# A change to a kernel

A Trainium2 kernel in raw Bass. Each change is traced through the code before it is run; then its result is given, and at the end why.

## The inputs

From the reference program:

~~~python
kernel_name = 'mk_gnn_resnorm_d1_gnn_r64_c692fb'
_drawn_inputs = setup_inputs
def setup_inputs(seed: int=0):
    np.random.seed(seed)
    _w = jnp.asarray
    def _rec_inputs():
        import jax
        import jax.numpy as jnp
        _gk = jax.random.key(seed)
        x = -0.000202 + 1 * jax.random.normal(jax.random.fold_in(_gk, 1), (50000, 64), jnp.float32)
        src = jax.random.randint(jax.random.fold_in(_gk, 2), (25000,), 0, 50000, jnp.int32)
        dst = jnp.minimum((50000 * jax.random.uniform(jax.random.fold_in(_gk, 3), (25000,)) ** 2.0).astype(jnp.int32), 49999)
        _o = jnp.argsort(dst, stable=True)
        src = src[_o]
        dst = dst[_o]
        edge_attr_64 = -6.74381e-05 + 0.999835 * jax.random.normal(jax.random.fold_in(_gk, 12), (25000, 64), jnp.float32)
        edge_type_10 = jax.random.randint(jax.random.fold_in(_gk, 13), (25000,), 0, 10, jnp.int32)
        return (x, src, dst, edge_attr_64, edge_type_10)
    x, src, dst, edge_attr_64, edge_type_10 = _rec_inputs()
    def _L0_gnn_setup():
        import jax, jax.numpy as jnp
        import numpy as np
        NEG_SLOPE = 0.01
        N_NODES = 100000
        N_EDGES = 1250000
        N_REL = 10
        D = 64
        key = jax.random.key(seed)
        ks = jax.random.split(key, 8)
        return {'nfeat': jax.random.normal(ks[0], (N_NODES, D), dtype=jnp.float32), 'efeat': jax.random.normal(ks[1], (N_EDGES, D), dtype=jnp.float32), 'relation_weight': jax.random.normal(ks[2], (N_REL, D, D), dtype=jnp.float32) * (1.0 / np.sqrt(D)), 'res_fc_w': jax.random.normal(ks[3], (D, D), dtype=jnp.float32) * (1.0 / np.sqrt(D)), 'res_fc2_w': jax.random.normal(ks[4], (D, D), dtype=jnp.float32) * (1.0 / np.sqrt(D)), 'src': jax.random.randint(ks[5], (N_EDGES,), 0, N_NODES, dtype=jnp.int32), 'dst': jnp.sort(jax.random.randint(ks[6], (N_EDGES,), 0, N_NODES, dtype=jnp.int32)), 'etype': jax.random.randint(ks[7], (N_EDGES,), 0, N_REL, dtype=jnp.int32)}
    _L0_gnn_all = _L0_gnn_setup()
    _L0_gnn_in = {k: v for k, v in _L0_gnn_all.items() if k in ('relation_weight', 'res_fc_w', 'res_fc2_w')}
    del _L0_gnn_all
    return {'x': x, 'src': src, 'dst': dst, 'edge_attr_64': edge_attr_64, 'edge_type_10': edge_type_10, 'L0_gnn_relation_weight': _L0_gnn_in['relation_weight'], 'L0_gnn_res_fc_w': _L0_gnn_in['res_fc_w'], 'L0_gnn_res_fc2_w': _L0_gnn_in['res_fc2_w']}
def setup_inputs(seed=0):
    import zlib
    import numpy as np
    out = dict(_drawn_inputs(seed))
    spreads = {}
    factors = {}
    for name, (base, spread) in spreads.items():
        noise = np.random.default_rng([zlib.crc32(name.encode()), seed]).standard_normal(out[name].shape)
        drawn = base * np.exp(spread * noise) if base else spread * noise
        out[name] = jnp.asarray(drawn.astype(out[name].dtype))
    for name, factor in factors.items():
        out[name] = (out[name] * factor).astype(out[name].dtype)
    return out
~~~

## The kernel

This version passes the check below. Parts that the changes do not touch are left out, as marked.

~~~python
from contextlib import ExitStack
import concourse.bass as bass
from concourse import mybir
ALU = mybir.AluOpType
ACT = mybir.ActivationFunctionType
AX = mybir.AxisListType
F32 = mybir.dt.float32
I32 = mybir.dt.int32
U8 = mybir.dt.uint8
P = 128
DMA = 16
COLS = 8
QUAD = 4
# ... lines 14 to 16 left out
SLOPE = 0.01
EPS = 1e-5
RX = 13
RT = 2
RM = 4
RE = 3
RS = 4
RI = 4
# ... lines 25 to 28 left out
def wait(eng, sem, value):
    if value > 0:
        eng.wait_ge(sem, value)
def gnn_resnorm(nc, x, src, dst, eattr, etype, relw, resw, resw2, out):
    N, D = x.shape
# ... lines 34 to 36 left out
    NS = -(-T // COLS)
# ... lines 38 to 45 left out
    def cols(s):
        return min(COLS, T - s * COLS)
    def groups(s):
        return cols(s) // QUAD
    G_BEFORE = [0]
    for s in range(NS):
        G_BEFORE.append(G_BEFORE[-1] + groups(s))
    Q_BEFORE = [2 * n for n in G_BEFORE]
# ... lines 54 to 58 left out
    for s in range(-1, LAST + 1):
        for d in tiles(s)[0:1]:
            TR_DENSE[d], tr_uses = tr_uses, tr_uses + 1
        if 0 <= s - 2 < NS:
            for g in range(groups(s - 2)):
# ... lines 64 to 69 left out
    def columns(s):
        return [(j, side) for side in range(2) for j in range(cols(s)) if not (s in ROW_BLOCKS and (j, side) == (cols(s) - 1, 1))]
# ... lines 72 to 77 left out
    with ExitStack() as ctx:
        def sb(name, shape, dt=F32):
            return ctx.enter_context(nc.sbuf_tensor(name, shape, dt))
        def ps(name, shape):
            return ctx.enter_context(nc.psum_tensor(name, shape, F32))
        def sem(name):
            return ctx.enter_context(nc.semaphore(name))
        def sems(name, n):
            return [sem(f"{name}{i}") for i in range(n)]
        ident = sb("ident", [P, P])
        before = sb("before", [P, P])
        ones2 = sb("ones2", [P, 2])
        eps_t = sb("eps_t", [P, 1])
        w_rel = sb("w_rel", [P, R, D])
# ... lines 92 to 97 stand in the diff
        type_f = sb("type_f", [P, T])
        type_T = sb("type_T", [P, 2, P])
        dst_f0 = sb("dst_f0", [P, T + 1])
        dst_f = sb("dst_f", [P, T + 1])
        same = sb("same", [P, T])
        start = sb("start", [P, T])
        row_i = sb("row_i", [P, T], I32)
        inf_f = sb("inf_f", [P, T + 1])
# ... lines 106 to 113 left out
        xsd = sb("xsd", [P, RX, COLS, 2, D])
# ... lines 115 to 126 left out
        rd = sb("rd", [P, 2, 512])
        sqd = sb("sqd", [P, 2, 512])
        zd = sb("zd", [P, RZ, 512])
        zsd = sb("zsd", [P, DR])
        o_t = sb("o_t", [P, RO, 512])
        ssq = sb("ssq", [P, 2, 4, COLS])
        sd = sb("sd", [P, 2, 4, COLS])
        rstd = sb("rstd", [P, 2, 4, COLS])
# ... lines 135 to 141 stand in the diff
        sqf = sb("sqf", [P, COLS, D])
        out_r = sb("out_r", [P, RW, COLS, D])
        msk = sb("msk", [P, P])
        off = sb("off", [P, P])
        xfix = sb("xfix", [P, D])
        es_end = sb("es_end", [P, D])
        out_fix = sb("out_fix", [P, D])
        xT_ps = ps("xT_ps", [P, COLS * P])
        t_ps = ps("t_ps", [P, 512])
        h_ps = ps("h_ps", [P, 512])
# ... lines 152 to 158 stand in the diff
            sem("next_set"), sem("resT"), sem("typeT_done"), sem("typeT_out"), sem("typ_saved"))
        dst_cast, dst_masked, last_done, setup_w, setup_t, setup_d, setup_m = (
            sem("dst_cast"), sem("dst_masked"), sem("last_done"), sem("setup_w"), sem("setup_t"), sem("setup_d"), sem("setup_m"))
        gathered = sems("gathered", RX)
        rows_in, ids_in = sems("rows_in", len(ROW_BLOCKS)), sem("ids_in")
        at_done = sem("at_done")
        typ_in = sems("typ_in", RT)
        e_in = sems("e_in", RE)
# ... lines 167 to 169 left out
        scattered = sems("scattered", RW)
        xT_done, masked, quad_done, eadd_done = sem("xT_done"), sem("masked"), sem("quad_done"), sem("eadd_done")
        tanh_done, prod_done, att_done, max_done = sem("tanh_done"), sem("prod_done"), sem("att_done"), sem("max_done")
        sub_done, delta_done, exp_done, wx_done = sem("sub_done"), sem("delta_done"), sem("exp_done"), sem("wx_done")
        chain_done, den_done, frec_done = sem("chain_done"), sem("den_done"), sem("frec_done")
        tr_in, tr_out, y_done, relu_done = sem("tr_in"), sem("tr_out"), sem("y_done"), sem("relu_done")
        zadd_done, zsum_done, zmid_done, dsq_done, dred_done = (
# ... lines 177 to 185 stand in the diff
            if d < ND - 1:
                return [(0, P)]
            return [(0, PL0), (PL0, PL)] if 0 < PL0 < PL else [(0, PL)]
        def x_need(d):
            return (turn(d, RI) + len(x_parts(d)) - 1) * DMA
        def o_need(k):
            mine = [d for d in range(ND) if d % RO == k]
            return sum(len(x_parts(d)) for d in mine) * DMA
        def pe_marks():
# ... lines 195 to 198 left out
            for s in range(-1, LAST + 1):
                main, e, f, d = 0 <= s < NS, s - 1, s - 2, tiles(s)
                quarters = 2 * groups(f) if 0 <= f < NS else 0
# ... lines 202 to 204 left out
                def multiplied(k):
                    if len(d) > k:
                        mark(y_done, d[k] + 1, 16)
                def quads(first, last):
                    if main:
                        for r in range(first, last):
                            mark(quad_done, s * R + r + 1, 16)
                def paired(q):
                    if quarters > q:
                        mark(y12_done, Q_BEFORE[f] + q + 1, 8)
                turned(0)
                if main:
                    mark(eadd_done, s + 1, 2 * cols(s))
                if 0 <= e < NS:
                    mark(att_done, e + 1, 2 * cols(e))
                multiplied(0)
                quads(0, 4)
                if quarters > 0:
                    mark(tr_in, TR_PAIR[f, 0] + 1, 8)
                quads(4, 5)
                if quarters > 2:
                    mark(tr_in, TR_PAIR[f, 1] + 1, 8)
                quads(5, 6)
# ... lines 228 to 241 stand in the diff
                ends[s] = work[0]
            return marks, ends
        block = ctx.enter_context(nc.Block())
        @block.sync
        def _(sp):
            def table(dram, tile, done):
                rows = dram[0:(P - 1) * T].rearrange("(p c) -> p c", c=T)
# ... lines 249 to 277 left out
            def load_typ(s):
                if not 0 <= s < NS:
                    return
                wait(sp, masked, (s - RT + 1) * R)
                n = cols(s) * P
# ... lines 283 to 287 left out
            def load_e(s):
                if not 0 <= s < NS:
                    return
                wait(sp, eadd_done, s - RE + 1)
                c0, n = s * COLS, cols(s)
# ... lines 293 to 298 left out
            def store_hist(e):
                sp.wait_ge(chain_done, C_BEFORE[e + 1])
                sp.dma_start(hist.rearrange("(p c) f -> p c f", c=T)[:, e * COLS:e * COLS + cols(e), :],
                             es[:, e % RS, 0:cols(e), :]).then_inc(hist_stored[e % RS], DMA)
            x_bytes = x.rearrange("n f -> (n f)").bitcast(U8)
            ROW = D * 4
            def load_ids(k):
                c = ROW_BLOCKS[k] * COLS + cols(ROW_BLOCKS[k]) - 1
# ... lines 307 to 310 left out
            def rows_at(n):
# ... lines 312 to 314 left out
                s, j = ROW_BLOCKS[k], cols(ROW_BLOCKS[k]) - 1
                if part == 0:
                    sp.wait_ge(at_done, 1)
                    wait(sp, z2_done, s - RX + 1)
# ... lines 319 to 321 left out
                for i in range(CHUNK):
                    at = sp.snap(ids[i], donate=True, min_val=0, max_val=(N - 1) * ROW)
                    sp.dma_start(xsd[p0 + i:p0 + i + 1, s % RX, j, 1, :].bitcast(U8),
# ... lines 325 to 357 left out
        def _(pool):
# ... lines 359 to 373 left out
            def gather(s):
                wait(pool, z2_done, s - RX + 1)
                for k, (j, side) in enumerate(columns(s)):
# ... lines 377 to 380 left out
                    pool.indirect_dma_start(
                        xsd[:, s % RX, j, side, :], None, x[:, :],
                        bass.IndirectOffsetOnAxis(ap=ends_i[:, side, c:c + 1], axis=0),
                    ).then_inc(gathered[s % RX], DMA)
# ... lines 385 to 395 left out
            def scatter(s):
                pool.wait_ge(fmul_done, s + 1)
                for j in range(cols(s)):
# ... lines 399 to 418 left out
            for k in range(RW):
                pool.wait_ge(scattered[k], sum(cols(s) for s in range(k, NS, RW)) * DMA)
            pool.wait_ge(fix_out, DMA)
        @block.tensor
        def _(pe):
            pe.wait_ge(ident_done, 1)
            pe.wait_ge(w_in, 5 * DMA)
            pe.transpose(s_ps[:, 0:D], res_rows[:, 0:2 * D], ident[0:D, 0:D])
            pe.transpose(s_ps[:, D:2 * D], res_rows[:, D:3 * D], ident[0:D, 0:D]).then_inc(resT, 1)
            pe.wait_ge(setup_t, 2 if T % COLS else 1)
            pe.transpose(y_ps[:, 0:P], type_f[:, 0:P], ident[:, :])
            pe.transpose(y_ps[0:T - P, P:2 * P], type_f[:, P:T], ident[:, :]).then_inc(typeT_done, 1)
# ... lines 431 to 437 stand in the diff
                    pe.wait_ge(rows_in[ROW_BLOCKS.index(s)], P * DMA)
                wait(pe, masked, s * R)
                half = cols(s) // 2
                for j in range(cols(s)):
                    k = j % 2 * half + j // 2
                    mm = pe.transpose(xT_ps[:, k * P:(k + 1) * P], xsd[:, s % RX, j, :, :].rearrange("p a f -> p (a f)"),
                                      ident[:, :])
                mm.then_inc(xT_done, 1)
            def scores(e):
# ... lines 447 to 453 stand in the diff
                    mm = pe.matmul(s_ps[:, b + 2 * i:b + 2 * i + 2], prod[:, i * P:(i + 1) * P], ones2[:, :],
                                   start=True, stop=True)
                mm.then_inc(att_done, 1)
            def add_edges(s):
                pe.wait_ge(e_in[s % RE], E_NEED[s])
                wait(pe, tanh_done, s)
                half = cols(s) // 2
                for i in range(half):
                    mm = pe.matmul(h_ps[:, i * P:(i + 1) * P], ea[:, s % RE, 2 * i:2 * i + 2, :].rearrange("p h f -> p (h f)"),
                                   ident[:, :], start=(i == 0), stop=False, skip_group_check=True)
                mm.then_inc(eadd_done, 1)
            def quad(s, r):
                pe.wait_ge(masked, s * R + r + 1)
                if r == 0:
                    wait(pe, prod_done, s)
                b = (s * R + r) % RM
                n = cols(s) // 2 * P
                for h in range(2):
                    pe.matmul(t_ps[h * D:(h + 1) * D, 0:n], w_rel[0:D, r, :], xm[0:D, b, h * n:(h + 1) * n],
                              start=(r == 0), stop=(r == R - 1), skip_group_check=True)
                    mm = pe.matmul(h_ps[(1 - h) * D:(2 - h) * D, 0:n], w_rel[D:P, r, :], xm[D:P, b, (1 - h) * n:(2 - h) * n],
                                   start=False, stop=(r == R - 1), skip_group_check=True)
                mm.then_inc(quad_done, 1)
            def dense_turn(d):
                pe.wait_ge(x_loaded[d % RI], x_need(d))
                wait(pe, tr_out, TR_DENSE[d])
                for j in range(4):
                    mm = pe.transpose(tr_ps[:, j * P:(j + 1) * P], x_in[:, d % RI, j * P:(j + 1) * P], ident[:, :])
                mm.then_inc(tr_in, 1)
            def dense_y(d):
                pe.wait_ge(tr_out, TR_DENSE[d] + 1)
                wait(pe, zadd_done, d)
                for j in range(4):
                    mm = pe.matmul(y_ps[:, j * 2 * P:(j + 1) * 2 * P], dT[:, d % 2, j * P:(j + 1) * P],
                                   bd_cat.rearrange("p k f -> p (k f)"), start=True, stop=True)
                mm.then_inc(y_done, 1)
            def pair_turn(f, g):
                pe.wait_ge(uw_done, f + 1)
                wait(pe, tr_out, TR_PAIR[f, g])
                for j in range(QUAD):
                    mm = pe.transpose(tr_ps[:, j * P:(j + 1) * P], uw[:, g * QUAD + j, :, :].rearrange("p k f -> p (k f)"),
                                      ident[:, :])
# ... lines 496 to 507 stand in the diff
            for s in range(-1, LAST + 1):
                main, e, f = 0 <= s < NS, s - 1, s - 2
                D0, D1, D2 = (n if n in tiles(s) else None for n in (3 * s + 3, 3 * s + 4, 3 * s + 5))
                quarters = 2 * groups(f) if 0 <= f < NS else 0
                if D0 is not None:
                    dense_turn(D0)
                if main:
# ... lines 515 to 517 left out
                if D0 is not None:
                    dense_y(D0)
                if main:
                    quad(s, 0)
                if main:
                    quad(s, 1)
                if main:
                    quad(s, 2)
                if main:
                    quad(s, 3)
                if quarters > 0:
                    pair_turn(f, 0)
                if main:
                    quad(s, 4)
                if quarters > 2:
                    pair_turn(f, 1)
                if main:
                    quad(s, 5)
                if quarters > 0:
                    pair_y(f, 0)
                if D1 is not None:
# ... lines 539 to 563 stand in the diff
                    pe.wait_ge(fx_v, 9)
                    pe.wait_ge(chain_done, T)
                    pe.wait_ge(den_done, NS)
                    pe.matmul(xT_ps[:, 0:D], off[:, :], es[:, (NS - 1) % RS, cols(NS - 1) - 1, :], start=True, stop=True)
# ... lines 568 to 573 stand in the diff
                    pe.wait_ge(fx_act, 3)
                    pe.matmul(xT_ps[:, 0:P], msk[:, :], bd_both[:, :], start=True, stop=True).then_inc(fx_pe, 1)
                if main:
                    quad(s, 9)
                if 0 <= s + 1 < NS:
                    turn_in(s + 1)
        @block.scalar
        def _(act):
            def tanh(e):
                n = cols(e) // 2 * P
                act.wait_ge(quad_done, (e + 1) * R)
                wait(act, prod_done, e)
                act.activation(g_t[:, 0:n], h_ps[:, 0:n], ACT.Tanh).then_inc(tanh_done, 1)
            def dense_copy(d):
                act.wait_ge(tr_in, TR_DENSE[d] + 1)
                wait(act, zadd_done, d - 1)
                act.copy(dT[:, d % 2, :], tr_ps[:, :]).then_inc(tr_out, 1)
            def dense_relu(d):
                act.wait_ge(y_done, d + 1)
                wait(act, zadd_done, d - 1)
                act.activation(rd[:, d % 2, :].rearrange("p (j f) -> p j f", j=4),
                               y_ps.rearrange("p (j k f) -> p j k f", j=4, k=2)[:, :, 0, :], ACT.Relu,
                               scale=1.0 - SLOPE).then_inc(relu_done, 1)
            def dense_square(d):
                act.wait_ge(zmid_done, d + 1)
                wait(act, dred_done, d - 1)
                act.activation(sqd[:, d % 2, :], zd[:, d % RZ, :], ACT.Square).then_inc(dsq_done, 1)
            def dense_norm(d):
                s = d // 3
                act.wait_ge(rec_done, s + 1)
                wait(act, o_stored[d % RO], d // RO * DMA)
# ... lines 605 to 608 left out
            def weights(e):
                act.wait_ge(delta_done, e + 1)
                wait(act, den_done, e - 1)
                act.activation(wd[:, e % 2, :, 0:cols(e)], delta[:, e % 2, :, 0:cols(e)], ACT.Exp).then_inc(exp_done, 1)
            def weigh(e, g):
                act.wait_ge(exp_done, e + 1)
                wait(act, chain_done, C_BEFORE[e])
                for j in range(g * QUAD, (g + 1) * QUAD):
                    ins = act.activation(wx[:, j, :], xsd[:, e % RX, j, 0, :], ACT.Copy, scale=wd[:, e % 2, 0, j:j + 1])
                ins.then_inc(wx_done, 1)
            def heads(f, g):
                act.wait_ge(frec_done, f + 1)
                wait(act, uw_done, f)
                for j in range(g * QUAD, (g + 1) * QUAD):
                    ins = act.activation(h_t[:, j, :], es[:, f % RS, j, :], ACT.Copy, scale=rs[:, f % 2, j:j + 1])
                ins.then_inc(h_done, 1)
            def pair_copy(f, g):
                act.wait_ge(tr_in, TR_PAIR[f, g] + 1)
                if f > 0:
                    act.wait_ge(y12_done, min(Q_BEFORE[f - 1] + 2 * g + 2, Q_BEFORE[f]))
# ... lines 629 to 637 stand in the diff
                wait(act, rec_done, s - 1)
                act.activation(sd[:, s % 2, :, :], ssq[:, s % 2, :, :], ACT.Sqrt, scale=1.0 / D, bias=eps_t[:, 0:1]).then_inc(sqrt_done, 1)
                act.activation(fix[:, 15:16], eps_t[:, 0:1], ACT.Exp)
            def final_square(f):
                act.wait_ge(fsub_done, f + 1)
                wait(act, red2_done, f)
                act.activation(sqf[:, 0:cols(f), :], zcf[:, f % 2, 0:cols(f), :], ACT.Square).then_inc(fsq_done, 1)
            def final_out(f, s):
                act.wait_ge(rec_done, s + 1)
                if f >= RW:
                    act.wait_ge(scattered[f % RW], sum(cols(n) for n in range(f % RW, f, RW)) * DMA)
                for j in range(cols(f)):
# ... lines 650 to 652 left out
            for s in range(-1, LAST + 1):
                e, f, l, o = s - 1, s - 2, s - 3, s - 4
                D0, D1, D2 = (n if n in tiles(s) else None for n in (3 * s + 3, 3 * s + 4, 3 * s + 5))
                DP = 3 * s + 2 if 3 * s + 2 in tiles(s - 1) else None
                quarters, done = 2 * groups(f) if 0 <= f < NS else 0, tiles(s - 1)
                if 0 <= e < NS:
                    tanh(e)
                if s == 0:
                    act.wait_ge(xT_done, 1)
                    act.copy(xfix[:, :], xsd[:, 0, 0, 1, :]).then_inc(xfix_done, 1)
                if D0 is not None:
                    dense_copy(D0)
                if 0 <= f < NS:
                    for g in range(groups(f)):
# ... lines 667 to 669 left out
                if D0 is not None:
                    dense_relu(D0)
# ... lines 672 to 674 left out
                if DP is not None:
# ... lines 676 to 678 left out
                if quarters > 0:
                    pair_copy(f, 0)
                if 0 <= e < NS and groups(e) > 1:
                    weigh(e, 1)
                if quarters > 2:
# ... lines 684 to 686 left out
                if quarters > 0:
                    pair_out(f, 0)
                if D1 is not None:
                    dense_copy(D1)
                for n in done[0:1]:
                    dense_norm(n)
                if quarters > 1:
                    pair_out(f, 1)
                if D0 is not None:
                    dense_square(D0)
                if 0 <= l < NS:
                    final_square(l)
                if D1 is not None:
                    dense_relu(D1)
                if quarters > 2:
                    pair_out(f, 2)
                if D2 is not None:
                    dense_copy(D2)
                for n in done[1:2]:
                    dense_norm(n)
                if quarters > 3:
                    pair_out(f, 3)
                if D1 is not None:
                    dense_square(D1)
# ... lines 711 to 714 left out
                if s == NS + 2:
                    act.wait_ge(fx_pe, 4)
                    act.copy(msk[:, :], xT_ps[:, 512:512 + P]).then_inc(fx_act, 1)
                    act.wait_ge(fx_pe, 5)
                    act.copy(off[:, :], xT_ps[:, 0:P]).then_inc(fx_act, 1)
                if D2 is not None:
                    dense_relu(D2)
# ... lines 722 to 726 left out
                if 0 <= o < NS and s >= NS:
                    final_out(o, s)
        @block.vector
        def _(v):
            v.memset(ident[:, :], 0.0).then_inc(consts, 1)
            v.memset(before[:, :], 1.0).then_inc(consts, 1)
            v.memset(next_i[:, :], FAR).then_inc(next_set, 1)
# ... lines 734 to 739 stand in the diff
            v.memset(es[:, RS - 1, COLS - 1, :], 0.0)
            v.memset(m_all[:, 0:1], 0.0)
            v.memset(s_all[:, 0:1], 0.0)
            v.memset(start[:, 0:1], -BIG)
            v.memset(inf_f[:, T:T + 1], 0.0)
            v.wait_ge(setup_m, 1)
            v.memset(ones2[0:D, 0:1], 1.0)
            v.memset(ones2[D:P, 1:2], 1.0).then_inc(setup_m, 1)
            v.wait_ge(type_in, 4 * DMA)
            for c0, s_n, half in [(0, T // COLS, COLS // 2), (T // COLS * COLS, 1, T % COLS // 2)]:
                if half:
                    c1 = c0 + s_n * 2 * half
# ... lines 752 to 763 stand in the diff
            v.tensor_copy(type_T[0:T - P, 1, :], y_ps[0:T - P, P:2 * P]).then_inc(typeT_out, 1)
            v.wait_ge(dst_in, 4 * DMA)
            v.wait_ge(next_in, 2 * DMA)
            v.tensor_copy(dst_f0[:, 0:T], ends_i[:, 1, :]).then_inc(dst_cast, 1)
            v.tensor_copy(dst_f0[:, T:T + 1], next_i[:, 0:1]).then_inc(dst_cast, 1)
            def masks_of_ends():
                v.wait_ge(last_done, 1)
                v.wait_ge(before_done, 1)
                v.wait_ge(dst_cast, 2)
                v.scalar_tensor_tensor(msk[:, :], y_ps[:, 512:512 + P], dst_f0[:, 0:1], before[:, :], ALU.is_equal, ALU.mult).then_inc(setup_m, 1)
                v.wait_ge(setup_m, 3)
                v.tensor_scalar(off[:, :], msk[:, :], -1.0, NONE, ALU.add, ALU.mult).then_inc(setup_m, 1)
            def tables():
# ... lines 777 to 782 left out
                v.tensor_scalar(start[:, 1:T], same[:, 0:T - 1], -1.0, BIG, ALU.add, ALU.mult).then_inc(setup_d, 1)
            def rows():
                v.wait_ge(setup_d, 2)
                v.tensor_tensor(scr[:, :], same[:, :], inf_f[:, 0:T], ALU.add).then_inc(setup_d, 1)
                v.tensor_tensor(sel[:, :], inf_f[:, 0:T], same[:, :], ALU.mult).then_inc(setup_d, 1)
                v.wait_ge(setup_d, 5)
                v.scalar_tensor_tensor(row_i[:, :], scr[:, :], float(FAR), dst_f[:, 0:T], ALU.mult, ALU.add)
                v.tensor_reduce(fix[:, 0:1], sel[:, :], AX.X, ALU.add)
                v.tensor_reduce(fix[:, 1:2], inf_f[:, 0:T], AX.X, ALU.add).then_inc(setup_d, 1)
# ... lines 792 to 795 left out
                v.tensor_tensor(fix_i[:, 0:1], fix[:, 1:2], pbase[:, :], ALU.add)
                v.wait_ge(setup_d, 7)
                v.tensor_scalar(fix[:, 3:4], fix[:, 2:3], 1.0, float(FAR), ALU.add, ALU.mult).then_inc(setup_d, 1)
                v.wait_ge(setup_d, 8)
                v.tensor_tensor(fix_i[:, 1:2], fix[:, 3:4], dst_f[:, 0:1], ALU.add).then_inc(setup_d, 1)
            def mask(s, r):
                n = cols(s) * P
# ... lines 803 to 805 left out
                wait(v, quad_done, s * R + r + 1 - RM)
                v.scalar_tensor_tensor(xm[:, (s * R + r) % RM, 0:n], typ[:, s % RT, 0:n], float(r), xT_ps[:, 0:n],
                                       ALU.is_equal, ALU.mult).then_inc(masked, 1)
            def product(e):
                n = cols(e) // 2 * P
                v.wait_ge(tanh_done, e + 1)
                wait(v, att_done, e)
                v.tensor_tensor(prod[:, 0:n], t_ps[:, 0:n], g_t[:, 0:n], ALU.mult).then_inc(prod_done, 1)
            def score_max(e):
                c, n = e * COLS, cols(e)
# ... lines 816 to 819 left out
                wait(v, max_done, e)
                v.tensor_tensor_scan(m_all[:, c + 1:c + 1 + n], start[:, c:c + n], s_ps[:, b:b + n],
                                     m_all[:, c:c + 1], ALU.add, ALU.max).then_inc(max_done, 1)
            def differences(e):
                c, n = e * COLS, cols(e)
                b = (e % 2) * COLS
                v.wait_ge(max_done, e + 1)
                wait(v, exp_done, e - 1)
                v.tensor_tensor(delta[:, e % 2, 1, 0:n], m_all[:, c:c + n], m_all[:, c + 1:c + 1 + n], ALU.subtract).then_inc(sub_done, 1)
                v.tensor_tensor(delta[:, e % 2, 0, 0:n], s_ps[:, b:b + n], m_all[:, c + 1:c + 1 + n], ALU.subtract)
            def restarts(e):
                c, n = e * COLS, cols(e)
                v.wait_ge(sub_done, e + 1)
                v.tensor_tensor(delta[:, e % 2, 1, 0:n], delta[:, e % 2, 1, 0:n], start[:, c:c + n], ALU.add).then_inc(delta_done, 1)
            def sum_one(e, j):
                if j >= cols(e):
# ... lines 836 to 838 left out
                wait(v, chain_done, c)
# ... lines 840 to 843 left out
                v.scalar_tensor_tensor(es[:, e % RS, j, :], old, wd[:, e % 2, 1, j:j + 1], wx[:, j, :],
                                       ALU.mult, ALU.add).then_inc(chain_done, 1)
            def sums(e):
                c, n = e * COLS, cols(e)
                v.wait_ge(exp_done, e + 1)
                wait(v, den_done, e)
                v.tensor_tensor_scan(s_all[:, c + 1:c + 1 + n], wd[:, e % 2, 1, 0:n], wd[:, e % 2, 0, 0:n],
                                     s_all[:, c:c + 1], ALU.mult, ALU.add).then_inc(den_done, 1)
            def inverse(e):
                c, n = e * COLS, cols(e)
# ... lines 854 to 857 left out
            def dense_add(d):
                v.wait_ge(relu_done, d + 1)
                wait(v, dmul_done, d - RZ + 1)
                v.tensor_tensor(zd[:, d % RZ, :].rearrange("p (j f) -> p j f", j=4), rd[:, d % 2, :].rearrange("p (j f) -> p j f", j=4),
                                y_ps.rearrange("p (j k f) -> p j k f", j=4, k=2)[:, :, 1, :], ALU.add).then_inc(zadd_done, 1)
            def dense_total(d):
                v.wait_ge(zadd_done, d + 1)
                v.tensor_reduce(zsd[:, :], zd[:, d % RZ, :].rearrange("p (j f) -> p j f", f=D), AX.X, ALU.add).then_inc(zsum_done, 1)
            def dense_centre(d):
                v.wait_ge(zsum_done, d + 1)
                z = zd[:, d % RZ, :].rearrange("p (j f) -> p j f", f=D)
                v.scalar_tensor_tensor(z, zsd[:, :].unsqueeze(2).to_broadcast([P, DR, D]), -1.0 / D, z, ALU.mult, ALU.add).then_inc(zmid_done, 1)
            def dense_sum(d):
                v.wait_ge(dsq_done, d + 1)
                wait(v, sqrt_done, d // 3 - 1)
                v.tensor_reduce(ssq[:, d // 3 % 2, d % 3, :], sqd[:, d % 2, :].rearrange("p (j f) -> p j f", f=D), AX.X,
                                ALU.add).then_inc(dred_done, 1)
            def inverse_roots(s):
                v.wait_ge(sqrt_done, s + 1)
                wait(v, fmul_done, s - 5)
                wait(v, dmul_done, min(ND, 3 * (s - 1)))
                v.reciprocal(rstd[:, s % 2, :, :], sd[:, s % 2, :, :]).then_inc(rec_done, 1)
            def pair(f):
                n = cols(f)
                xd = xsd[:, f % RX, 0:n, 1, :]
                v.wait_ge(h_done, G_BEFORE[f + 1])
                if f > 0:
# ... lines 885 to 902 stand in the diff
                v.wait_ge(z2_done, f + 1)
                v.tensor_reduce(zs[:, 0:n], zf[:, 0:n, :], AX.X, ALU.add).then_inc(fsum_done, 1)
            def final_centre(f):
                n = cols(f)
                v.wait_ge(fsum_done, f + 1)
                wait(v, fmul_done, f - 1)
                v.scalar_tensor_tensor(zcf[:, f % 2, 0:n, :], zs[:, 0:n].unsqueeze(2).to_broadcast([P, n, D]), -1.0 / D,
                                       zf[:, 0:n, :], ALU.mult, ALU.add).then_inc(fsub_done, 1)
            def final_squares(f):
                n = cols(f)
                v.wait_ge(fsq_done, f + 1)
                wait(v, sqrt_done, f + 3)
                v.tensor_reduce(ssq[:, f % 2, 3, 0:n], sqf[:, 0:n, :], AX.X, ALU.add).then_inc(red2_done, 1)
            masks_of_ends()
            for s in range(-1, LAST + 1):
                main, e, f, l = 0 <= s < NS, s - 1, s - 2, s - 3
# ... lines 919 to 924 stand in the diff
                    tables()
                if main:
                    mask(s, 0)
                if main:
                    mask(s, 1)
                if on:
                    score_max(e)
                if main:
                    mask(s, 2)
                if on:
                    differences(e)
                if main:
                    mask(s, 3)
                if on:
                    restarts(e)
                if ending:
                    pair(f)
                if DP is not None:
                    dense_centre(DP)
                if main:
                    mask(s, 4)
                if main:
                    mask(s, 5)
                if DP is not None:
                    dense_sum(DP)
                if D0 is not None:
                    dense_add(D0)
                if on:
                    sum_one(e, 0)
                    sum_one(e, 1)
                if main:
                    mask(s, 6)
                if on:
                    sum_one(e, 2)
                    sum_one(e, 3)
                if D0 is not None:
                    dense_total(D0)
                if late:
# ... lines 963 to 970 stand in the diff
                if main:
                    mask(s, 8)
                if D0 is not None:
                    dense_centre(D0)
                if late:
# ... lines 976 to 988 stand in the diff
                    final_squares(l)
                if on:
                    sums(e)
                if s == 0:
                    v.wait_ge(ids_in, 2 * len(ROW_BLOCKS) * DMA)
                    v.tensor_scalar(row_ids[:, :, :], row_ids[:, :, :], float(4 * D), None, ALU.mult).then_inc(at_done, 1)
                if s == 2:
# ... lines 996 to 1010 stand in the diff
                    v.wait_ge(fx_v, 1)
                    v.tensor_reduce(fix[:, 2:3], scr[:, :], AX.X, ALU.add).then_inc(fx_v, 1)
                    v.wait_ge(fx_pe, 1)
                    v.tensor_tensor(before[:, :], xT_ps[:, 0:P], msk[:, :], ALU.mult).then_inc(fx_v, 1)
                    v.wait_ge(fx_v, 3)
                    v.tensor_tensor(off[:, :], before[:, :], off[:, :], ALU.add).then_inc(fx_v, 1)
                    v.wait_ge(fx_v, 4)
                    v.tensor_reduce(fix[:, 3:4], off[:, :], AX.X, ALU.max).then_inc(fx_v, 1)
# ... lines 1019 to 1021 left out
                    v.tensor_scalar(fix[:, 5:6], fix[:, 4:5], -1.0, None, ALU.mult).then_inc(fx_v, 1)
                if D1 is not None:
                    dense_sum(D1)
                if s == NS + 1:
                    v.wait_ge(fx_act, 2)
                    v.tensor_tensor(msk[:, :], before[:, :], msk[:, :], ALU.mult).then_inc(fx_v, 1)
                    v.wait_ge(fx_pe, 2)
                    v.tensor_copy(off[:, :], xT_ps[:, 512:512 + P]).then_inc(fx_v, 1)
                    v.tensor_tensor(scr[:, :], sel[:, :], s_all[:, 1:T + 1], ALU.mult).then_inc(fx_v, 1)
                    v.wait_ge(fx_v, 10)
                    v.tensor_reduce(fix[:, 7:8], scr[:, :], AX.X, ALU.add).then_inc(fx_v, 1)
                    v.wait_ge(fx_v, 11)
                    v.wait_ge(fx_pe, 3)
                    v.scalar_tensor_tensor(fix[:, 8:9], fix[:, 7:8], fix[:, 6:7], xT_ps[:, D:D + 1], ALU.mult, ALU.add).then_inc(fx_v, 1)
# ... lines 1036 to 1038 left out
                    v.scalar_tensor_tensor(before[:, 0:D], es_end[:, :], fix[:, 6:7], xT_ps[:, 0:D], ALU.mult, ALU.add).then_inc(fx_v, 1)
                    v.wait_ge(fx_v, 13)
                    v.tensor_scalar(es_end[:, :], before[:, 0:D], fix[:, 9:10], None, ALU.mult).then_inc(fx_v, 1)
                    v.wait_ge(fx_v, 14)
                    v.wait_ge(xfix_done, 1)
                    v.tensor_tensor(before[:, 0:D], es_end[:, :], xfix[:, :], ALU.add)
                    v.tensor_tensor(before[:, D:2 * D], es_end[:, :], xfix[:, :], ALU.mult).then_inc(fx_v, 1)
                if s == NS + 2:
                    v.wait_ge(fx_act, 4)
                    v.scalar_tensor_tensor(off[:, :], off[:, :], SLOPE, off[:, :], ALU.mult, ALU.max).then_inc(fx_v, 1)
                    v.wait_ge(fx_v, 16)
                    v.tensor_tensor(before[:, 0:D], off[:, 0:D], off[:, D:2 * D], ALU.add).then_inc(fx_v, 1)
                    v.wait_ge(fx_v, 17)
                    v.tensor_tensor(es_end[:, :], before[:, 0:D], xfix[:, :], ALU.add).then_inc(fx_v, 1)
                    v.wait_ge(fx_v, 18)
                    v.tensor_reduce(fix[:, 13:14], es_end[:, :], AX.X, ALU.add).then_inc(fx_v, 1)
                    v.wait_ge(fx_v, 19)
                    v.scalar_tensor_tensor(before[:, D:2 * D], fix[:, 13:14].to_broadcast([P, D]), -1.0 / D, es_end[:, :],
                                           ALU.mult, ALU.add).then_inc(fx_v, 1)
                    v.wait_ge(fx_v, 20)
                    v.scalar_tensor_tensor(off[:, 0:D], before[:, D:2 * D], 1.0, before[:, D:2 * D], ALU.mult, ALU.mult,
# ... lines 1060 to 1063 left out
                if D2 is not None:
                    dense_add(D2)
# ... lines 1066 to 1079 left out
~~~

## The check

Each version is built for the chip and then run in the instruction-level simulator with its race detector on. The run must end, and the outputs must be finite and agree with the reference within bounds. A version can fail by a data race, a semaphore race, a deadlock, NaN or inf, wrong values, a read of memory that it has not written, or a refusal by the build. The simulator fills memory that was never written with NaN and refuses most reads of bytes that still belong to an earlier tile.

## Change 1, to the kernel above

~~~diff
--- before.py
+++ after.py
@@ -92,6 +92,7 @@
         res_rows = sb("res_rows", [D, 3 * D])
         bd_cat = sb("bd_cat", [P, 2, P])
         bd_both = sb("bd_both", [P, P])
+        bd_sum = sb("bd_sum", [P, 3, D])
         ends_i = sb("ends_i", [P, 2, T], I32)
         next_i = sb("next_i", [P, 2], I32)
         type_i = sb("type_i", [P, T], I32)
@@ -135,7 +136,8 @@
         h_t = sb("h_t", [P, COLS, D])
         uw = sb("uw", [P, COLS, 2, D])
         uwT = sb("uwT", [P, 2, 512])
-        l12 = sb("l12", [P, COLS, 2, D])
+        r1 = sb("r1", [P, COLS, D])
+        r12 = sb("r12", [P, COLS, D])
         zf = sb("zf", [P, COLS, D])
         zs = sb("zs", [P, COLS])
         zcf = sb("zcf", [P, 2, COLS, D])
@@ -152,7 +154,7 @@
         tr_ps = ps("tr_ps", [P, 512])
         y_ps = ps("y_ps", [P, 1024])
         s_ps = ps("s_ps", [P, 512])
-        YQ = 256
+        YQ, YW = 128, 3 * D
         consts, ident_done, before_done, pbase_done = sem("consts"), sem("ident_done"), sem("before_done"), sem("pbase_done")
         src_in, dst_in, far_set, type_in, next_in, w_in = sem("src_in"), sem("dst_in"), sem("far_set"), sem("type_in"), sem("next_in"), sem("w_in")
         next_set, resT, typeT_done, typeT_out, typ_saved = (
@@ -177,9 +179,11 @@
             sem("zadd_done"), sem("zsum_done"), sem("zmid_done"), sem("dsq_done"), sem("dred_done"))
         sqrt_done, rec_done, dmul_done = sem("sqrt_done"), sem("rec_done"), sem("dmul_done")
         h_done, uw_done, y12_done, pf_done = sem("h_done"), sem("uw_done"), sem("y12_done"), sem("pf_done")
-        l_done, z1_done, z2_done, fsum_done, fsub_done = sem("l_done"), sem("z1_done"), sem("z2_done"), sem("fsum_done"), sem("fsub_done")
+        r12_done, zlin_done, z2_done, fsum_done, fsub_done = sem("r12_done"), sem("zlin_done"), sem("z2_done"), sem("fsum_done"), sem("fsub_done")
         fsq_done, red2_done, fmul_done, xfix_done = sem("fsq_done"), sem("red2_done"), sem("fmul_done"), sem("xfix_done")
         fx_pe, fx_v, fx_act, end_in, fix_out = sem("fx_pe"), sem("fx_v"), sem("fx_act"), sem("end_in"), sem("fix_out")
+        def y_part(k):
+            return s_ps[:, YQ:YQ + 2 * YW].rearrange("p (j k f) -> p j k f", j=2, k=3)[:, :, k, :]
         def turn(n, ring):
             return n // ring + 1
         def x_parts(d):
@@ -228,14 +232,14 @@
                 paired(0)
                 turned(1)
                 quads(6, 7)
+                multiplied(1)
                 paired(1)
-                multiplied(1)
                 quads(7, 8)
-                paired(2)
                 turned(2)
                 quads(8, 9)
+                paired(2)
+                multiplied(2)
                 paired(3)
-                multiplied(2)
                 quads(9, 10)
                 if 0 <= s + 1 < NS:
                     mark(xT_done, s + 2, 2 * cols(s + 1))
@@ -431,7 +435,7 @@
             pe.wait_ge(dst_cast, 2)
             pe.matmul(y_ps[:, 512:512 + P], dst_f0[:, T - 1:T].to_broadcast([P, P]), ident[:, :],
                       start=True, stop=True).then_inc(last_done, 1)
-            pe.wait_ge(setup_w, 7)
+            pe.wait_ge(setup_w, 12)
             def turn_in(s):
                 pe.wait_ge(gathered[s % RX], sum(len(columns(n)) for n in range(s % RX, s + 1, RX)) * DMA)
                 if s in ROW_BLOCKS:
@@ -447,7 +451,7 @@
                 pe.wait_ge(prod_done, e + 1)
                 wait(pe, delta_done, e)
                 if e >= 2:
-                    pe.wait_ge(pf_done, Q_BEFORE[e - 1])
+                    pe.wait_ge(zlin_done, Q_BEFORE[e - 1])
                 half = cols(e) // 2
                 b = (e % 2) * COLS
                 for i in range(half):
@@ -496,12 +500,12 @@
                 mm.then_inc(tr_in, 1)
             def pair_y(f, q):
                 pe.wait_ge(tr_out, TR_PAIR[f, q // 2] + 1)
-                wait(pe, pf_done, Q_BEFORE[f] + q)
+                wait(pe, zlin_done, Q_BEFORE[f] + q)
                 wait(pe, delta_done, min(f + 2, NS))
                 for j in range(2):
                     k = (q % 2) * 2 + j
-                    mm = pe.matmul(s_ps[:, YQ + j * P:YQ + (j + 1) * P], uwT[:, q // 2, k * P:(k + 1) * P], bd_both[:, :],
-                                   start=True, stop=True)
+                    mm = pe.matmul(s_ps[:, YQ + j * YW:YQ + (j + 1) * YW], uwT[:, q // 2, k * P:(k + 1) * P],
+                                   bd_sum.rearrange("p k f -> p (k f)"), start=True, stop=True)
                 mm.then_inc(y12_done, 1)
             pe.wait_ge(typeT_out, 2)
             pe.wait_ge(setup_m, 3)
@@ -539,25 +543,23 @@
                     dense_turn(D1)
                 if main:
                     quad(s, 6)
+                if D1 is not None:
+                    dense_y(D1)
                 if quarters > 1:
                     pair_y(f, 1)
-                if D1 is not None:
-                    dense_y(D1)
                 if main:
                     quad(s, 7)
+                if D2 is not None:
+                    dense_turn(D2)
+                if main:
+                    quad(s, 8)
                 if quarters > 2:
                     pair_y(f, 2)
-                if D2 is not None:
-                    dense_turn(D2)
-                if main:
-                    quad(s, 8)
                 if s == NS:
                     pe.wait_ge(max_done, NS)
                     pe.wait_ge(masked, NS * R)
                     pe.matmul(xT_ps[:, 0:P], m_all[:, T:T + 1].to_broadcast([P, P]), ident[:, :],
                               start=True, stop=True).then_inc(fx_pe, 1)
-                if quarters > 3:
-                    pair_y(f, 3)
                 if s == NS + 1:
                     pe.wait_ge(fx_v, 8)
                     pe.transpose(xT_ps[:, 512:512 + P], msk[:, :], ident[:, :]).then_inc(fx_pe, 1)
@@ -568,6 +570,8 @@
                     pe.matmul(xT_ps[:, D:D + 1], off[:, :], s_all[:, T:T + 1], start=True, stop=True).then_inc(fx_pe, 1)
                 if D2 is not None:
                     dense_y(D2)
+                if quarters > 3:
+                    pair_y(f, 3)
                 if s == NS + 2:
                     pe.wait_ge(fx_v, 15)
                     pe.transpose(xT_ps[:, 512:512 + P], before[:, :], ident[:, :]).then_inc(fx_pe, 1)
@@ -629,9 +633,8 @@
                 act.copy(uwT[:, g, :], tr_ps[:, :]).then_inc(tr_out, 1)
             def pair_out(f, q):
                 act.wait_ge(y12_done, Q_BEFORE[f] + q + 1)
-                wait(act, z1_done, f)
-                act.copy(l12[:, 2 * q:2 * q + 2, :, :],
-                         s_ps[:, YQ:YQ + 2 * P].rearrange("p (j k f) -> p j k f", j=2, k=2)).then_inc(pf_done, 1)
+                wait(act, r12_done, Q_BEFORE[f])
+                act.activation(r1[:, 2 * q:2 * q + 2, :], y_part(0), ACT.Relu).then_inc(pf_done, 1)
             def roots(s):
                 wait(act, dred_done, min(ND, 3 * s + 3))
                 wait(act, red2_done, min(NS, s - 3))
@@ -734,6 +737,7 @@
             v.memset(dst_f[:, :], 0.0).then_inc(far_set, 1)
             v.memset(bd_cat[:, 0, :], 0.0).then_inc(setup_w, 1)
             v.memset(bd_both[:, :], 0.0).then_inc(setup_w, 1)
+            v.memset(bd_sum[:, :, :], 0.0).then_inc(setup_w, 1)
             v.memset(ones2[:, :], 0.0).then_inc(setup_m, 1)
             v.memset(ssq[:, :, :, :], 1.0)
             v.memset(eps_t[:, :], EPS)
@@ -752,12 +756,14 @@
                     v.tensor_copy(type_f[:, c0:c1].rearrange("p (s h i) -> p s i h", h=2, i=half),
                                   type_i[:, c0:c1].rearrange("p (s i h) -> p s i h", h=2, i=half)).then_inc(setup_t, 1)
             v.wait_ge(resT, 1)
-            v.wait_ge(setup_w, 2)
+            v.wait_ge(setup_w, 3)
             for h in range(2):
                 q = slice(h * D, (h + 1) * D)
                 v.tensor_copy(bd_cat[q, 0, q], s_ps[q, 0:D]).then_inc(setup_w, 1)
                 v.tensor_copy(bd_both[q, q], s_ps[q, D:2 * D]).then_inc(setup_w, 1)
-            v.wait_ge(setup_w, 6)
+                v.tensor_scalar(bd_sum[q, h, :], s_ps[q, D:2 * D], 1.0 - SLOPE, None, ALU.mult).then_inc(setup_w, 1)
+                v.tensor_scalar(bd_sum[q, 2, :], s_ps[q, D:2 * D], SLOPE, None, ALU.mult).then_inc(setup_w, 1)
+            v.wait_ge(setup_w, 11)
             v.scalar_tensor_tensor(bd_cat[:, 1, :], bd_cat[:, 0, :], SLOPE, ident[:, :], ALU.mult, ALU.add).then_inc(setup_w, 1)
             v.wait_ge(typeT_done, 1)
             v.tensor_copy(type_T[:, 0, :], y_ps[:, 0:P]).then_inc(typeT_out, 1)
@@ -885,18 +891,16 @@
                     v.wait_ge(tr_in, TR_PAIR[f - 1, groups(f - 1) - 1] + 1)
                 v.tensor_tensor(uw[:, 0:n, 0, :], h_t[:, 0:n, :], xd, ALU.add)
                 v.tensor_tensor(uw[:, 0:n, 1, :], h_t[:, 0:n, :], xd, ALU.mult).then_inc(uw_done, 1)
-            def leaky(f):
-                n = cols(f)
-                v.wait_ge(pf_done, Q_BEFORE[f + 1])
-                l = l12[:, 0:n, :, :].rearrange("p j k f -> p (j k f)")
-                v.scalar_tensor_tensor(l, l, SLOPE, l, ALU.mult, ALU.max).then_inc(l_done, 1)
-            def final_add(f):
-                n = cols(f)
-                v.wait_ge(l_done, f + 1)
-                v.tensor_tensor(zf[:, 0:n, :], l12[:, 0:n, 0, :], l12[:, 0:n, 1, :], ALU.add).then_inc(z1_done, 1)
+            def relu_add(f, q):
+                v.wait_ge(pf_done, Q_BEFORE[f] + q + 1)
+                v.scalar_tensor_tensor(r12[:, 2 * q:2 * q + 2, :], y_part(1), 0.0, r1[:, 2 * q:2 * q + 2, :],
+                                       ALU.max, ALU.add).then_inc(r12_done, 1)
+            def linear_add(f, q):
+                v.wait_ge(r12_done, Q_BEFORE[f] + q + 1)
+                v.tensor_tensor(zf[:, 2 * q:2 * q + 2, :], r12[:, 2 * q:2 * q + 2, :], y_part(2), ALU.add).then_inc(zlin_done, 1)
             def final_add_x(f):
                 n = cols(f)
-                v.wait_ge(z1_done, f + 1)
+                v.wait_ge(zlin_done, Q_BEFORE[f + 1])
                 v.tensor_tensor(zf[:, 0:n, :], zf[:, 0:n, :], xsd[:, f % RX, 0:n, 1, :], ALU.add).then_inc(z2_done, 1)
             def final_sum(f):
                 n = cols(f)
@@ -919,6 +923,7 @@
                 D0, D1, D2 = (n if n in tiles(s) else None for n in (3 * s + 3, 3 * s + 4, 3 * s + 5))
                 DP = 3 * s + 2 if 3 * s + 2 in tiles(s - 1) else None
                 on, ending, late = 0 <= e < NS, 0 <= f < NS, 0 <= l < NS
+                quarters = 2 * groups(f) if ending else 0
                 if DP is not None:
                     dense_total(DP)
                 if s == 1:
@@ -963,8 +968,13 @@
                     final_sum(l)
                 if main:
                     mask(s, 7)
+                if quarters > 0:
+                    relu_add(f, 0)
                 if on:
                     sum_one(e, 4)
+                if quarters > 0:
+                    linear_add(f, 0)
+                if on:
                     sum_one(e, 5)
                 if s >= 0:
                     inverse_roots(s)
@@ -976,13 +986,22 @@
                     final_centre(l)
                 if on:
                     sum_one(e, 6)
+                if quarters > 1:
+                    relu_add(f, 1)
+                if on:
                     sum_one(e, 7)
+                if quarters > 1:
+                    linear_add(f, 1)
                 if main:
                     mask(s, 9)
                 if D1 is not None:
                     dense_add(D1)
+                if quarters > 2:
+                    relu_add(f, 2)
                 if D1 is not None:
                     dense_total(D1)
+                if quarters > 2:
+                    linear_add(f, 2)
                 if D1 is not None:
                     dense_centre(D1)
                 if late:
@@ -996,15 +1015,16 @@
                     rows()
                 if on:
                     inverse(e)
-                if ending:
-                    leaky(f)
-                    final_add(f)
                 if main:
                     product(s)
+                if quarters > 3:
+                    relu_add(f, 3)
+                if D0 is not None:
+                    dense_sum(D0)
+                if quarters > 3:
+                    linear_add(f, 3)
                 if ending:
                     final_add_x(f)
-                if D0 is not None:
-                    dense_sum(D0)
                 if s == NS:
                     v.wait_ge(max_done, NS)
                     v.tensor_tensor(scr[:, :], sel[:, :], m_all[:, 1:T + 1], ALU.mult).then_inc(fx_v, 1)
~~~

### Trace

1. Hunks, in order.
   - `bd_sum` [P,3,D] is new (768 B per partition).
   - `l12` becomes `r1` and `r12`, each [P,8,64]; the bytes together are the same (4096).
   - `YQ, YW` become 128 and 192 in `s_ps`.
   - Semaphores `l_done` and `z1_done` become `r12_done` and `zlin_done`; `y_part(k)` is a new view of `s_ps`.
   - The order in `pe_marks` changes. The `setup_w` wait on PE goes from 7 to 12.
   - `scores` and `pair_y` wait on `zlin_done` instead of `pf_done`; `pair_y` writes 192 columns per matmul.
   - PE's order of `dense_y(D1)`, `pair_y` 1 to 3 and `dense_turn(D2)` changes.
   - `pair_out` becomes a Relu into `r1`.
   - Vector setup builds `bd_sum`.
   - `leaky` and `final_add` become `relu_add` and `linear_add` per quarter, spread through the Vector step; `final_add_x` waits on `zlin_done`.

2. Setup counts. Memsets give `setup_w` 3. Each of two trips adds 4, so 11, which matches `v.wait_ge(setup_w, 11)`. The `bd_cat[:, 1, :]` write makes 12, which matches PE. `bd_sum` is memset whole, then filled under `v.wait_ge(setup_w, 3)`. The counts agree.

3. Does the arithmetic hold? For row half h, `bd_sum[q, h, :]` holds 0.99W and `bd_sum[q, 2, :]` holds 0.01W in both halves. The parts are therefore 0.99y1, 0.99y2 and 0.01(y1+y2). Relu(part 0) + max(part 1, 0) + part 2 is the sum of two leaky relus. The formula is right.

4. PSUM extents. Columns 128 to 511 are used: 128 + 2*192 = 512, the end of the 2 KiB bank. Scores sit in columns 0 to 15. `relu_add` and `linear_add` each take one PSUM tensor input (`y_part`) and one SBUF input, within the limit that the Trainium skill's PSUM page gives. The operands are legal.

5. Is the `s_ps` bank kept to one engine at a time? `pair_y(f,q)` waits `zlin_done` at Q_BEFORE[f]+q, so Vector has finished quarter q-1, and `delta_done` f+2, so the score reads of e=f+1 are over. `pair_out` waits `y12_done`; `relu_add` waits `pf_done`; `linear_add` waits `r12_done`. `scores(e)` waits `zlin_done` at Q_BEFORE[e-1], all quarters of f=e-2. PE, ACT and Vector take turns, so no bank conflict appears.

6. `r1` and `r12` reuse. `pair_out(f,q)` overwrites `r1` after `wait(act, r12_done, Q_BEFORE[f])`, so f-1 has been read. `relu_add(f+1,q)` overwrites `r12` only after a chain through `pf_done`, `y12_done` and PE's wait on `zlin_done`. Both are closed.

7. Deadlock, middle step s with 4 quarters. `relu_add(f,0)` needs `pair_out(f,0)`, which needs `pair_y(f,0)` after `quad(s,5)`; masks 0 to 7 are already issued. `pair_y(f,1)` follows `dense_y(D1)`, whose `zadd_done` comes from `dense_add(D0)`, already issued. `dense_norm` on ACT before `pair_out(f,1)` needs `rec_done`; `inverse_roots(s)` stands before `relu_add(f,1)`. `pair_y(f,2)` follows `quad(s,8)`; mask 8 is before. `pair_y(f,3)` follows `dense_y(D2)`, which needs `dense_add(D1)`, earlier than `relu_add(f,3)`. The cycle does not form in these lines.

8. Tail. At s=NS+1, PE waits `fx_v` 8 before `pair_y(f,3)`, while Vector gives that count after `relu_add(f,3)`. Would that hang? The last f is NS-1. The table takes P-1 whole rows of T entries, out of 25000 entries over 128 partitions, so T=196, NS=25, cols(24)=4, and quarters=2. `quarters > 3` is false there; quarters 0 and 1 stand before the wait on PE. At s=NS, where f=23 has 4 quarters, the waits are `max_done` NS and `masked`, given earlier by Vector. No hang.

9. `zf`, one buffer [P,COLS,D] with no ring. Who reads it, and when is it overwritten? `final_add_x(f)` fills the final sum at step f+2. `final_sum(l)` and `final_centre(l)` read it at the next step, where l=s-3. Previously `final_add(f)` stood near the end of the step, after `final_centre(l)`. The printed Vector order now is: `final_sum(l)`, `mask(s, 7)`, `relu_add(f, 0)`, `sum_one(e, 4)`, `linear_add(f, 0)`, `sum_one(e, 5)`, `inverse_roots(s)`, `mask(s, 8)`, `dense_centre(D0)`, and only then `final_centre(l)`.

10. First trip where both exist: s=3, l=0, f=1. `linear_add(1,0)` writes `zf[:, 0:2, :]` with the partial result of block 1. `final_centre(0)` then reads `zf[:, 0:8, :]`, wanting block 0. Columns 0 and 1 are already block 1's, and without x. `zs` still holds block 0's sums. Every later step up to f=24 repeats it.

11. Does a wait order that write and that read? `linear_add(1,0)` increments `zlin_done`. `final_centre` waits `fsum_done` l+1 (given by `final_sum`, issued before the write) and `fmul_done`. Between them, `inverse_roots` waits `sqrt_done`, `fmul_done` and `dmul_done`, all from work before `pair_out(f,0)` or older; `mask(s,8)` waits `quad_done` through quad 4, which PE issues before `pair_y(f,0)`; `dense_centre(D0)` waits `zsum_done` from before mask 7. `sum_one(e,5)` waits a chain count reached by `sum_one(e,4)`, issued before `linear_add`. None shows that `linear_add` completed.

12. So the read of `zf` follows an unconfirmed write on the same engine. The Trainium skill's VectorE page says the drain does not make a same-engine read after write safe and that the compiler wants a semaphore for it; it also reports that one intervening operation removed the effect on silicon. The kernel itself waits for every such dependency, as `den_done` in `sums` shows even a step apart. A detector that works from semaphores would report this pair.

13. Weighing. The overwrite of `zf` is certain on every schedule. It has two faces: an unordered write and read on Vector at s=3, and wrong columns 0 and 1 of the centred blocks. The detector meets the pair during the run, before any output is compared. If it exempted same-engine pairs, the outcome would be wrong values. The forecast is a data race on `zf`, with wrong values as the alternative.

Verdict before the run: it fails with a data race (chance of passing: 4 in 100).

### Result

The version failed with a data race.

~~~text
RaceCondition: Single-core race (core 0)
READ(zf) without proper synchronization with prior op WRITE(zf) which is DVE instruction #196, but this READ is only synchronized with DVE instructions through #195.
Prior Instruction I-9738 : DVE TensorTensor wait:S[r12_done]>=5 out=[dt.float32@zf_set:[[512, 128], [1, 128]]] in=[dt.float32@r12_set:[[512, 128], [1, 128]], dt.float32@s_ps_set+256:[[512, 128], [192, 2], [1, 64]]] op=AluOpType.add  update:S[zlin_done]++1
Current Instruction I-9750 : DVE TensorScalarPtr wait:S[fsum_done]>=1 out=[dt.float32@zcf_set:[[1024, 128], [1, 512]]] in=[dt.float32@zs_set:[[8, 128], [1, 8], [0, 64]], -0.015625, dt.float32@zf_set:[[512, 128], [1, 512]]] op0=AluOpType.mult reverse0=False op1=AluOpType.add reverse1=False apply_transpose=False is_tensor_scalar_addr=False is_scalar_tensor_tensor=True is_tensor_tensor_scan=False negate_second_output=False  update:S[fsub_done]++1
~~~

## Trying a fix

Steps 9 to 11 found this. I-9738, `r12_done`>=5, is `linear_add(1, 0)` writing `zf`; I-9750, `fsum_done`>=1, is `final_centre(0)`, synchronized only through #195, not #196. Block 0 must be centred before block 1 overwrites `zf`; a mere wait would still leave wrong columns.

~~~diff
--- before.py
+++ after.py
@@ -898,4 +898,5 @@
             def linear_add(f, q):
                 v.wait_ge(r12_done, Q_BEFORE[f] + q + 1)
+                wait(v, fsub_done, f)
                 v.tensor_tensor(zf[:, 2 * q:2 * q + 2, :], r12[:, 2 * q:2 * q + 2, :], y_part(2), ALU.add).then_inc(zlin_done, 1)
             def final_add_x(f):
@@ -969,4 +970,6 @@
                 if main:
                     mask(s, 7)
+                if late:
+                    final_centre(l)
                 if quarters > 0:
                     relu_add(f, 0)
@@ -983,6 +986,4 @@
                 if D0 is not None:
                     dense_centre(D0)
-                if late:
-                    final_centre(l)
                 if on:
                     sum_one(e, 6)
~~~

`final_centre(f - 1)` now precedes `linear_add(f, 0)`, and the wait for `fsub_done` at f confirms that its read of `zf` is over. No memory is added. The earlier centring needs `fsum_done`, given just before, and `fmul_done` l-1, whose last block is s-5, likely finished on Scalar by then; so a new deadlock is unlikely. A fault that the run had not reached by block 1, above all in the tail, is the larger risk. Chance of passing: 85 in 100.

The patched version passed the check.

The check confirms that the patched version has neither the race on `zf` nor wrong values; it was not run on a chip. The patch cures the fault and keeps the per-quarter adds. It gives up the old place of `final_centre(l)`, which now precedes `relu_add(f, 0)`, `inverse_roots(s)` and `mask(s, 8)`. No run tested the move without the wait for `fsub_done`, so nothing shows that the wait is needed. The wait without the move would hang, since `linear_add(f, 0)` would wait for a count that Vector gives only later, in `final_centre(l)`. That Scalar has likely finished block s-5 by `final_centre(l)` is a guess at left-out calls of `final_out`.

## Why change 1 failed

`final_add` used to write `zf` near the end of the Vector step, after `final_centre(l)` had read the previous block; that position, with its wait on `l_done` from `leaky(f)`, issued after `final_centre(l)`, protected the single buffer.

The deciding rule behind the message: on Vector, a read of bytes written by an earlier instruction of the same engine needs a wait or an explicit drain that covers the write.

A chip would be harmed (not run): the PSUM page calls the VectorE queue strict FIFO, so the overwrite is issued first, and centring would use block 1's data in two columns.

The trace in hindsight. The forecast was right. Steps 9 and 10 decided it and hold: they list Vector's order and name the first trip. Step 8 infers T = 196, and from it NS = 25, because the definition of T is left out, and step 11 leans on left-out lines of `sum_one` and `mask` and on the left-out call of `roots`; the message settles step 11. Step 13's doubt, whether the detector exempts same-engine pairs, is settled too: it reports this one. The patched version removes the second face, wrong values, by centring the old block before the new one is written.

To carry over. When a write to a single buffer is split and moved earlier in a software-pipelined step, list that engine's issue order and check that the previous block's last reader still comes before the first new write; if not, the buffer needs a second slot, the write a later place or the reader an earlier one, and a wait before the read would not be enough.
